# A change to a kernel

A Trainium2 kernel in Tile for eight cores. Each change is traced through the code before it is run; then its result is given, and at the end why.

## The reference

~~~python
import numpy as np
import jax
import jax.numpy as jnp
def _softmax(x, axis=-1):
    return jax.nn.softmax(x, axis=axis)
def _gelu(x):
    return jax.nn.gelu(x, approximate=True)
def _silu(x):
    return jax.nn.silu(x)
def _sigmoid(x):
    return jax.nn.sigmoid(x)
def _layernorm(x, axis=-1, eps=1e-05):
    m = jnp.mean(x, axis=axis, keepdims=True)
    v = jnp.var(x, axis=axis, keepdims=True)
    return (x - m) / jnp.sqrt(v + eps)
def _scatter_add(tgt, idx, src, axis=0):
    return tgt.at[idx].add(src)
def _segment_sum(src, seg, n):
    return jax.ops.segment_sum(src, seg, n)
kernel_name = 'mk_sandwich_d1_jaxref_r4_15874d'
def setup_float32(seed: int=0):
    np.random.seed(seed)
    _w = jnp.asarray
    def _L0_attn_setup():
        import jax, jax.numpy as jnp
        import numpy as np
        import math
        D_MODEL = 1024
        NUM_HEADS = 32
        NUM_KV_HEADS = 8
        HEAD_DIM = D_MODEL // NUM_HEADS
        GROUP = NUM_HEADS // NUM_KV_HEADS
        SEQ_LEN = 512
        BATCH = 2
        ROPE_THETA = 10000.0
        def apply_rope(x, start_pos=0):
            b, h, s, hd = x.shape
            inv_freq = 1.0 / ROPE_THETA ** (jnp.arange(0, hd, 2, dtype=jnp.float32) / hd)
            pos = jnp.arange(start_pos, start_pos + s, dtype=jnp.float32)
            ang = pos[:, None] * inv_freq[None, :]
            cos = jnp.cos(ang).astype(x.dtype)
            sin = jnp.sin(ang).astype(x.dtype)
            xr = x[..., 0::2]
            xi = x[..., 1::2]
            out_r = xr * cos - xi * sin
            out_i = xr * sin + xi * cos
            return jnp.stack([out_r, out_i], axis=-1).reshape(b, h, s, hd)
        key = jax.random.key(0)
        ks = jax.random.split(key, 5)
        qkv_dim = HEAD_DIM * (NUM_HEADS + 2 * NUM_KV_HEADS)
        scale = 1.0 / math.sqrt(D_MODEL)
        return {'x': jax.random.normal(ks[0], (BATCH, SEQ_LEN, D_MODEL), jnp.float32), 'w_qkv': jax.random.normal(ks[1], (qkv_dim, D_MODEL), jnp.float32) * scale, 'b_qkv': jax.random.normal(ks[2], (qkv_dim,), jnp.float32) * 0.01, 'w_o': jax.random.normal(ks[3], (D_MODEL, D_MODEL), jnp.float32) * scale, 'b_o': jax.random.normal(ks[4], (D_MODEL,), jnp.float32) * 0.01}
    _L0_attn_in = _L0_attn_setup()
    def _L0_ffn_setup():
        import jax, jax.numpy as jnp
        import numpy as np
        B, S, D_IN, D_OUT = (2, 512, 1024, 1024)
        E, K, R = (8, 2, 16)
        SCALING = 32.0 / 16.0
        key = jax.random.key(0)
        ks = jax.random.split(key, 6)
        x = jax.random.normal(ks[0], (B, S, D_IN), dtype=jnp.float32)
        gate_w = jax.random.normal(ks[1], (E, D_IN), dtype=jnp.float32) * 0.02
        base_w = jax.random.normal(ks[2], (D_OUT, D_IN), dtype=jnp.float32) * 0.02
        base_b = jax.random.normal(ks[3], (D_OUT,), dtype=jnp.float32) * 0.02
        lora_A = jax.random.normal(ks[4], (E, R, D_IN), dtype=jnp.float32) * 0.02
        lora_B = jax.random.normal(ks[5], (E, D_OUT, R), dtype=jnp.float32) * 0.02
        return {'x': x, 'gate_w': gate_w, 'base_w': base_w, 'base_b': base_b, 'lora_A': lora_A, 'lora_B': lora_B}
    _L0_ffn_in = _L0_ffn_setup()
    _d = {'L0_attn_x': _L0_attn_in['x'], 'L0_attn_w_qkv': _L0_attn_in['w_qkv'], 'L0_attn_b_qkv': _L0_attn_in['b_qkv'], 'L0_attn_w_o': _L0_attn_in['w_o'], 'L0_attn_b_o': _L0_attn_in['b_o'], 'L0_ffn_gate_w': _L0_ffn_in['gate_w'], 'L0_ffn_base_w': _L0_ffn_in['base_w'], 'L0_ffn_base_b': _L0_ffn_in['base_b'], 'L0_ffn_lora_A': _L0_ffn_in['lora_A'], 'L0_ffn_lora_B': _L0_ffn_in['lora_B']}
    _x0 = _d['L0_attn_x']
    _d['L0_attn_x'] = jax.random.normal(jax.random.fold_in(jax.random.key(0), 1), (4, 512, 1024), dtype=_x0.dtype)
    del _x0
    return _d
def reference_float32(L0_attn_x, L0_attn_w_qkv, L0_attn_b_qkv, L0_attn_w_o, L0_attn_b_o, L0_ffn_gate_w, L0_ffn_base_w, L0_ffn_base_b, L0_ffn_lora_A, L0_ffn_lora_B):
    def _L0_attn_ref(x, w_qkv, b_qkv, w_o, b_o):
        import jax, jax.numpy as jnp
        import numpy as np
        import math
        D_MODEL = 1024
        NUM_HEADS = 32
        NUM_KV_HEADS = 8
        HEAD_DIM = D_MODEL // NUM_HEADS
        GROUP = NUM_HEADS // NUM_KV_HEADS
        SEQ_LEN = 512
        BATCH = 2
        ROPE_THETA = 10000.0
        def apply_rope(x, start_pos=0):
            b, h, s, hd = x.shape
            inv_freq = 1.0 / ROPE_THETA ** (jnp.arange(0, hd, 2, dtype=jnp.float32) / hd)
            pos = jnp.arange(start_pos, start_pos + s, dtype=jnp.float32)
            ang = pos[:, None] * inv_freq[None, :]
            cos = jnp.cos(ang).astype(x.dtype)
            sin = jnp.sin(ang).astype(x.dtype)
            xr = x[..., 0::2]
            xi = x[..., 1::2]
            out_r = xr * cos - xi * sin
            out_i = xr * sin + xi * cos
            return jnp.stack([out_r, out_i], axis=-1).reshape(b, h, s, hd)
        bs, seq_len, d_model = x.shape
        qkv = x @ w_qkv.T + b_qkv
        q_dim = NUM_HEADS * HEAD_DIM
        kv_dim = NUM_KV_HEADS * HEAD_DIM
        q, k, v = jnp.split(qkv, [q_dim, q_dim + kv_dim], axis=-1)
        q = q.reshape(bs, seq_len, NUM_HEADS, HEAD_DIM).transpose(0, 2, 1, 3)
        k = k.reshape(bs, seq_len, NUM_KV_HEADS, HEAD_DIM).transpose(0, 2, 1, 3)
        v = v.reshape(bs, seq_len, NUM_KV_HEADS, HEAD_DIM).transpose(0, 2, 1, 3)
        q = apply_rope(q, 0)
        k = apply_rope(k, 0)
        k = jnp.repeat(k, GROUP, axis=1)
        v = jnp.repeat(v, GROUP, axis=1)
        scores = jnp.einsum('bhqd,bhkd->bhqk', q, k) / math.sqrt(HEAD_DIM)
        causal = jnp.tril(jnp.ones((seq_len, seq_len), dtype=bool))
        scores = jnp.where(causal[None, None, :, :], scores, jnp.float32(-1e+20))
        attn = jax.nn.softmax(scores, axis=-1)
        out = jnp.einsum('bhqk,bhkd->bhqd', attn, v)
        out = out.transpose(0, 2, 1, 3).reshape(bs, seq_len, d_model)
        return out @ w_o.T + b_o
    def _L0_ffn_ref(x, gate_w, base_w, base_b, lora_A, lora_B):
        import jax, jax.numpy as jnp
        import numpy as np
        B, S, D_IN, D_OUT = (2, 512, 1024, 1024)
        E, K, R = (8, 2, 16)
        SCALING = 32.0 / 16.0
        gate_logits = jnp.einsum('bsd,ed->bse', x, gate_w)
        weights, selected = jax.lax.top_k(gate_logits, K)
        weights = jax.nn.softmax(weights.astype(jnp.float32), axis=2).astype(x.dtype)
        result = jnp.einsum('bsd,od->bso', x, base_w) + base_b
        w_full = jnp.sum(jax.nn.one_hot(selected, E, dtype=x.dtype) * weights[..., None], axis=2)
        low = jnp.einsum('bsd,erd->ebsr', x, lora_A)
        lora_out = jnp.einsum('ebsr,eor,bse->bso', low, lora_B, w_full)
        result = result + SCALING * lora_out
        return result
    x = L0_attn_x
    x = x + _layernorm(_L0_attn_ref(_layernorm(x, axis=-1), L0_attn_w_qkv, L0_attn_b_qkv, L0_attn_w_o, L0_attn_b_o), axis=-1)
    x = x + _layernorm(_L0_ffn_ref(_layernorm(x, axis=-1), L0_ffn_gate_w, L0_ffn_base_w, L0_ffn_base_b, L0_ffn_lora_A, L0_ffn_lora_B), axis=-1)
    return x
_drawn_inputs = setup_float32
def setup_float32(seed=0):
    import zlib
    import numpy as np
    out = dict(_drawn_inputs(seed))
    spreads = {}
    factors = {'L0_ffn_base_b': 3.351}
    for name, (base, spread) in spreads.items():
        noise = np.random.default_rng([zlib.crc32(name.encode()), seed]).standard_normal(out[name].shape)
        drawn = base * np.exp(spread * noise) if base else spread * noise
        out[name] = jnp.asarray(drawn.astype(out[name].dtype))
    for name, factor in factors.items():
        out[name] = (out[name] * factor).astype(out[name].dtype)
    return out
def setup_inputs():
    return {k: jnp.asarray(v).astype(jnp.bfloat16) for k, v in setup_float32(0).items()}
def reference(**inputs):
    out = reference_float32(**{k: v.astype(jnp.float32) for k, v in inputs.items()})
    return jax.tree.map(lambda v: v.astype(jnp.bfloat16), out)
~~~

## The kernel

This version passes the check below.

~~~python
import math
from contextlib import ExitStack
import ml_dtypes
import numpy as np
import concourse.bass as bass
import concourse.tile as tile
from concourse import mybir
from concourse.kernels.custom_comms.operand import DstId, remote_transfer
from concourse.libnrt import (
    PhysicalAddress,
    get_dma_mask_from_physical,
    logical_to_physical_core_id,
)
BF = mybir.dt.bfloat16
F32 = mybir.dt.float32
ACT = mybir.ActivationFunctionType
ALU = mybir.AluOpType
AX = mybir.AxisListType
GROUPS = [list(range(8))]
EPS = 1e-5
def input_shard_spec():
    return {
        "L0_attn_x": (("core_a", "core_b"), None, None),
        "L0_attn_w_o": (("core_a", "core_b", "hbm"), None),
        "L0_ffn_base_w": (("core_a", "core_b", "hbm"), None),
        "L0_ffn_lora_A": (("core_a", "core_b", "hbm"), None, None),
        "L0_ffn_lora_B": (None, ("core_a", "core_b", "hbm"), None),
    }
def _consts():
    p = np.arange(128)
    t = np.arange(512)
    inv = 1.0 / 10000.0 ** (np.arange(0, 32, 2, dtype=np.float32) / 32)
    ang = t[None, :].astype(np.float32) * inv[(p % 32) // 2][:, None]
    cos = np.cos(ang)
    sin = np.sin(ang) * np.where(p % 2 == 0, -1.0, 1.0)[:, None]
    perm = np.zeros((128, 128), np.float32)
    perm[p ^ 1, p] = 1.0
    ident = np.eye(128, dtype=np.float32)
    keep = np.where(p[None, :] >= p[:, None], 3e38, 0.0)
    mask = np.zeros((128, 512), np.float32)
    mask[:, 384:] = np.where(p[None, :] > p[:, None], -1e30, 0.0)
    negsel = np.zeros((128, 128), np.float32)
    negsel[p % 32 == 0, :] = -1.0
    blk = (p[:, None] // 32 == np.arange(4)[None, :]).astype(np.float32)
    ones = np.ones((128, 128), np.float32)
    first = np.concatenate([ident, perm, ones], 1)
    second = np.concatenate([cos, sin, keep, keep, blk, negsel, mask], 1)
    return np.concatenate([first, second], 1).astype(ml_dtypes.bfloat16)
C_ID, C_PERM, C_ONE, C_COS, C_SIN, C_KEEP, C_BLK, C_SEL, C_MASK, C_END = np.cumsum(
    [0, 128, 128, 128, 512, 512, 256, 4, 128, 512]
).tolist()
SAFE = 29.0
def kernel(tc, ins, outs):
    nc = tc.nc
    out = outs[0]
    x = ins["L0_attn_x"]
    w_qkv, b_qkv = ins["L0_attn_w_qkv"], ins["L0_attn_b_qkv"]
    w_o, b_o = ins["L0_attn_w_o"], ins["L0_attn_b_o"]
    gate_w = ins["L0_ffn_gate_w"]
    base_w, base_b = ins["L0_ffn_base_w"], ins["L0_ffn_base_b"]
    lora_A, lora_B = ins["L0_ffn_lora_A"], ins["L0_ffn_lora_B"]
    scale = 1.0 / math.sqrt(32.0)
    of = out.rearrange("b s d -> (b s) d")
    ctab = nc.inline_tensor(_consts(), name="ctab")
    hs_sp = nc.sync.partition_id() % 2
    hs_act = nc.scalar.partition_id() % 2
    with (
        tc.sbuf_pool(name="sb", bufs=1) as sb,
        tc.psum_pool(name="ps", bufs=2) as ps,
        nc.allow_low_precision("bf16 intermediates"),
        nc.allow_non_contiguous_dma("small weights"),
        ExitStack() as es,
        ExitStack() as early,
    ):
        ea = early.enter_context(tc.sbuf_pool(name="ea", bufs=1))
        wk = early.enter_context(tc.sbuf_pool(name="wk", bufs=2))
        nc.scalar.preload_act_table_set("natural_log_exp_and_others")
        xs = ea.tile([128, 4, 1024], BF, name="xs")
        ct = sb.tile([128, C_END], BF, name="ct")
        wq = ea.tile([128, 6, 1024], BF, name="wq")
        wor = ea.tile([128, 1024], BF, name="wor")
        wbs = ea.tile([128, 1024], BF, name="wbs")
        las = ea.tile([16, 1024], BF, name="las")
        lbs = ea.tile([128, 8, 16], BF, name="lbs")
        gws = ea.tile([8, 1024], BF, name="gws")
        brq = ea.tile([1, 768], BF, name="brq")
        brow = ea.tile([1, 512], BF, name="brow")
        borow = sb.tile([1, 2, 1024], BF, name="borow")
        xo = sb.tile([128, 2, 1024], BF, name="xo")
        def load_x(t):
            nc.sync.dma_start(out=xs[:, t, :], in_=x[0, t * 128 : (t + 1) * 128, :])
        nc.scalar.dma_start(out=ct[:, 0:C_COS], in_=ctab[:, 0:C_COS])
        for t in range(4):
            load_x(t)
        for i in range(2):
            nc.scalar.dma_start(
                out=wq[:, 4 + i, :],
                in_=w_qkv[bass.ds(hs_act * 128 + 1024 + 256 * i, 128), :],
            )
        def load_q(g):
            rows = w_qkv[bass.ds(hs_sp * 512, 512), :]
            nc.sync.dma_start(
                out=wq[:, g, :],
                in_=rows.rearrange("(j g d) i -> g j d i", j=4, g=4)[g],
            )
        load_q(0)
        nc.scalar.dma_start(out=ct[:, C_COS:], in_=ctab[:, C_COS:])
        nc.scalar.dma_start(
            out=brq[:, 0:512], in_=b_qkv[bass.ds(hs_act * 512, 512)].unsqueeze(0)
        )
        for i in range(2):
            nc.scalar.dma_start(
                out=brq[:, 512 + 128 * i : 640 + 128 * i],
                in_=b_qkv[bass.ds(hs_act * 128 + 1024 + 256 * i, 128)].unsqueeze(0),
            )
        for g in range(1, 4):
            load_q(g)
        nc.sync.dma_start(out=wor[:], in_=w_o[:, :])
        nc.sync.dma_start(out=wbs[:], in_=base_w[:, :])
        nc.sync.dma_start(out=las[:], in_=lora_A[0, :, :])
        nc.sync.dma_start(out=gws[:], in_=gate_w[:, :])
        nc.sync.dma_start(out=lbs[:], in_=lora_B[:, :, :].rearrange("e o r -> o e r"))
        nc.sync.dma_start(out=borow[:, 0, :], in_=b_o[:].unsqueeze(0))
        nc.sync.dma_start(out=borow[:, 1, :], in_=base_b[:].unsqueeze(0))
        for t in range(2):
            nc.sync.dma_start(
                out=xo[:, t, :], in_=x[0, bass.ds(hs_sp * 256 + t * 128, 128), :]
            )
        ident = ct[:, C_ID : C_ID + 128]
        one128 = ct[0:1, C_ONE : C_ONE + 128]
        expo = sb.tile([128, 2], F32, name="expo")
        nc.gpsimd.memset(expo[:, 0:1], -0.5)
        nc.gpsimd.memset(expo[:, 1:2], -1.0)
        mT = ea.tile([128, 4, 512], BF, name="mT")
        nc.gpsimd.memset(mT[:], 0.0)
        mpad = ea.tile([128, 4, 128], BF, name="mpad")
        nc.gpsimd.memset(mpad[:], 0.0)
        iota = sb.tile([128, 8], F32, name="iota")
        nc.gpsimd.iota(
            iota[:], pattern=[[1, 8]], base=0, channel_multiplier=0,
            allow_small_or_imprecise_dtypes=True,
        )
        nc.gpsimd.tensor_copy(
            out=brow[:].rearrange("p (g j d) -> p g j d", j=4, g=4),
            in_=brq[:, 0:512].rearrange("p (j g d) -> p g j d", j=4, g=4),
        )
        wos = ea.tile([128, 2, 4, 128], BF, name="wos")
        for a in range(2):
            nc.gpsimd.tensor_copy(
                out=wos[:, a, :, :].rearrange("p g (j d) -> p g j d", j=4),
                in_=wor[:, a * 512 : (a + 1) * 512].rearrange(
                    "p (j g d) -> p g j d", j=4, g=4
                ),
            )
        pack_o = ea.tile([128, 1024], BF, name="pack_o")
        pack_f = ea.tile([128, 1280], BF, name="pack_f")
        ag_o = sb.tile([128, 8, 1024], BF, name="ag_o")
        ag_f = sb.tile([128, 8, 1280], BF, name="ag_f")
        xa = [sb.tile([128, 2, 256], BF, name=f"xa{g}") for g in range(4)]
        gath = [sb.tile([128, 7, 1024], BF, name=f"gath{t}") for t in range(2)]
        cc = es.enter_context(
            tc.collective(
                replica_groups=GROUPS,
                shared_outs=[ag_o[:], ag_f[:]]
                + [a[:] for a in xa]
                + [a[:] for a in gath],
                sems=8,
            )
        )
        s_ago, s_agf = cc.sems[0:2]
        s_xa, s_out = cc.sems[2:6], cc.sems[6:8]
        def mm(o, l, r, start=True, stop=True):
            nc.tensor.matmul(o, l, r, start=start, stop=stop, skip_group_check=True)
        def ln_stats(halves, name):
            st = wk.tile([128, 2, 6], F32, name="st_" + name)
            for i, h in enumerate(halves):
                nc.vector.bn_stats(out=st[:, i, :], in_=h)
            mv = wk.tile([128, 2], F32, name="mv_" + name)
            nc.vector.bn_aggr(out=mv[:], in_=st[:].rearrange("p a b -> p (a b)"))
            rs = wk.tile([128, 2], F32, name="rs_" + name)
            nc.gpsimd.tensor_scalar_add(rs[:, 0:1], mv[:, 1:2], EPS)
            nc.gpsimd.tensor_tensor(
                out=rs[:, 1:2], in0=rs[:, 0:1], in1=expo[:, 0:1], op=ALU.pow
            )
            return mv[:, 0:1], rs[:, 1:2]
        xT = ea.tile([128, 8, 512], BF, name="xT")
        for t in range(4):
            mean, rstd = ln_stats([xs[:, t, 0:512], xs[:, t, 512:1024]], "ln1")
            xl = wk.tile([128, 1024], BF, name="xl")
            nc.vector.tensor_scalar(
                out=xl[:], in0=xs[:, t, :], scalar1=mean, scalar2=rstd,
                op0=ALU.subtract, op1=ALU.mult,
            )
            pt = ps.tile([128, 8, 128], BF, name="pt", tag="t")
            for kt in range(8):
                nc.tensor.transpose(
                    pt[:, kt, :], xl[:, kt * 128 : (kt + 1) * 128], ident
                )
            if t % 2:
                nc.scalar.copy(out=xT[:, :, t * 128 : (t + 1) * 128], in_=pt[:])
            else:
                nc.vector.tensor_copy(out=xT[:, :, t * 128 : (t + 1) * 128], in_=pt[:])
        wqT = [ea.tile([128, 8, 128], BF, name=f"wqT{i}") for i in range(6)]
        def turn(src, dst, eng):
            pt = ps.tile([128, 8, 128], BF, name="pt", tag="t")
            for kt in range(8):
                nc.tensor.transpose(pt[:, kt, :], src(kt), ident)
            if eng == "act":
                nc.scalar.copy(out=dst, in_=pt[:])
            else:
                nc.vector.tensor_copy(out=dst, in_=pt[:])
        def turn_q(i, eng):
            turn(lambda kt: wq[:, i, kt * 128 : (kt + 1) * 128], wqT[i][:], eng)
        for i in (4, 0, 5):
            turn_q(i, "act")
        pb = ps.tile([128, 5], F32, name="pb", tag="o")
        one1 = ct[0:1, C_ONE : C_ONE + 1]
        for g in range(4):
            mm(pb[:, g : g + 1], brow[:, g * 128 : (g + 1) * 128], one1)
        mm(pb[:, 4:5], brq[:, 512:640], one1)
        bcol = sb.tile([128, 5], F32, name="bcol")
        nc.vector.tensor_copy(out=bcol[:], in_=pb[:])
        qk = [ea.tile([128, 512], BF, name=f"qk{g}") for g in range(5)]
        sq = [ea.tile([128, 512], BF, name=f"sq{g}") for g in range(5)]
        cosT, sinT = ct[:, C_COS : C_COS + 512], ct[:, C_SIN : C_SIN + 512]
        def project(g, eng):
            pq = ps.tile([128, 512], F32, name="pq", tag="t")
            for kt in range(8):
                mm(pq[:], wqT[g][:, kt, :], xT[:, kt, :], kt == 0, kt == 7)
            qb = wk.tile([128, 512], BF, name="qb")
            if eng == "act":
                nc.scalar.activation(
                    out=qb[:], in_=pq[:], func=ACT.Identity, bias=bcol[:, g : g + 1]
                )
            else:
                nc.vector.tensor_scalar(
                    out=qb[:], in0=pq[:], scalar1=bcol[:, g : g + 1], scalar2=None,
                    op0=ALU.add,
                )
            pr = ps.tile([128, 512], F32, name="pr", tag="t")
            mm(pr[:], ct[:, C_PERM : C_PERM + 128], qb[:])
            nc.gpsimd.tensor_mul(out=sq[g][:], in0=qb[:], in1=qb[:])
            t1 = wk.tile([128, 512], BF, name="t1")
            nc.vector.tensor_mul(out=t1[:], in0=qb[:], in1=cosT)
            t2 = wk.tile([128, 512], BF, name="t2")
            nc.vector.tensor_mul(out=t2[:], in0=pr[:], in1=sinT)
            nc.vector.tensor_add(out=qk[g][:], in0=t1[:], in1=t2[:])
        project(4, "act")
        project(0, "act")
        vs = ea.tile([128, 4, 128], BF, name="vs")
        pv = ps.tile([128, 4, 128], F32, name="pv", tag="o")
        for t in range(4):
            mm(pv[:, t, :], one128, brq[:, 640:768], True, False)
            for kt in range(8):
                mm(
                    pv[:, t, :], xT[:, kt, t * 128 : (t + 1) * 128], wqT[5][:, kt, :],
                    False, kt == 7,
                )
        nc.vector.tensor_copy(out=vs[:], in_=pv[:])
        kT = qk[4]
        aT = [ea.tile([128, 2, 256], BF, name=f"aT{g}") for g in range(4)]
        def row_max(g):
            m32 = wk.tile([128, 4, 4], F32, name="m32")
            for qt in range(4):
                w = (qt + 1) * 128
                for j in range(4):
                    js = slice(32 * j, 32 * j + 32)
                    s = ps.tile([128, 512], F32, name="s", tag="t")
                    mm(s[:, 0:w], qk[g][js, qt * 128 : w], kT[js, 0:w])
                    junk = wk.tile([128, 512], BF, name="junk")
                    nc.vector.tensor_tensor_reduce(
                        out=junk[:, 0:w], in0=s[:, 0:w],
                        in1=ct[:, C_MASK + 512 - w : C_MASK + 512],
                        scale=1.0, scalar=-3e38, op0=ALU.add, op1=ALU.max,
                        accum_out=m32[:, qt, j : j + 1],
                    )
            nc.gpsimd.tensor_copy(
                out=mpad[:].rearrange("p q (j r) -> p q j r", j=4)[:, :, :, 0],
                in_=m32[:],
            )
            pm = ps.tile([128, 512], BF, name="pm", tag="t")
            for qt in range(4):
                nc.tensor.transpose(
                    pm[:, qt * 128 : (qt + 1) * 128], mpad[:, qt, :], ident
                )
            nc.vector.tensor_copy(out=mT[:, g, :], in_=pm[:])
        def attend(g, use_max):
            po = ps.tile([128, 512], F32, name="po", tag="o")
            pz = ps.tile([128, 512], F32, name="pz", tag="o")
            for kt in range(4):
                q0 = kt * 128
                w = 512 - q0
                for jp in range(2):
                    st = ps.tile([128, 2, 512], F32, name="st", tag="big")
                    for jj in range(2):
                        j = jp * 2 + jj
                        js = slice(32 * j, 32 * j + 32)
                        mm(
                            st[:, jj, 0:w], kT[js, q0 : q0 + 128], qk[g][js, q0:512],
                            True, not use_max,
                        )
                        if use_max:
                            mm(
                                st[:, jj, 0:w], ct[js, C_SEL : C_SEL + 128],
                                mT[js, g, q0:512], False, True,
                            )
                    pT = wk.tile([128, 2, 512], BF, name="pT", bufs=6)
                    nc.scalar.activation(
                        out=pT[:, :, 0:w], in_=st[:, :, 0:w], func=ACT.Exp, scale=scale
                    )
                    nc.vector.tensor_tensor(
                        out=pT[:, :, 0:128], in0=pT[:, :, 0:128],
                        in1=ct[:, C_KEEP : C_KEEP + 256].rearrange(
                            "p (a b) -> p a b", a=2
                        ),
                        op=ALU.min,
                    )
                    for jj in range(2):
                        j = jp * 2 + jj
                        js = slice(32 * j, 32 * j + 32)
                        mm(po[js, q0:512], vs[:, kt, js], pT[:, jj, 0:w], kt == 0, kt == 3)
                        mm(
                            pz[js, q0:512], ct[:, C_ONE : C_ONE + 32], pT[:, jj, 0:w],
                            kt == 0, kt == 3,
                        )
            zs = wk.tile([128, 512], F32, name="zs", bufs=1)
            nc.vector.tensor_copy(out=zs[:], in_=pz[:])
            rz = wk.tile([128, 512], F32, name="rz", bufs=1)
            nc.gpsimd.tensor_tensor(
                out=rz[:], in0=zs[:], in1=expo[:, 1:2].to_broadcast([128, 512]),
                op=ALU.pow,
            )
            nc.vector.tensor_mul(
                out=aT[g][:].rearrange("p h t -> p (h t)"), in0=po[:], in1=rz[:]
            )
        turn(
            lambda i: wos[:, i // 4, i % 4, :],
            pack_o[:].rearrange("p (a b) -> p a b", a=8), "dve",
        )
        cc.remote_dma_broadcast_einops(
            ag_o[:], pack_o[:], remote_sem=s_ago, repeat="R p f -> S p R f"
        )
        turn(
            lambda kt: wbs[:, kt * 128 : (kt + 1) * 128],
            pack_f[:, 0:1024].rearrange("p (a b) -> p a b", a=8), "dve",
        )
        pt = ps.tile([128, 8, 128], BF, name="pt", tag="t")
        for kt in range(8):
            nc.tensor.transpose(
                pt[:, 0, kt * 16 : (kt + 1) * 16],
                las[:, kt * 128 : (kt + 1) * 128], ident[0:16, 0:16],
            )
            nc.tensor.transpose(
                pt[:, 2, kt * 8 : (kt + 1) * 8],
                gws[:, kt * 128 : (kt + 1) * 128], ident[0:8, 0:8],
            )
        nc.tensor.transpose(pt[:, 1, :], lbs[:].rearrange("p e r -> p (e r)"), ident)
        nc.vector.tensor_copy(
            out=pack_f[:, 1024:1280], in_=pt[:, 0:2, :].rearrange("p a b -> p (a b)")
        )
        gT = sb.tile([128, 8, 8], BF, name="gT")
        nc.vector.tensor_copy(
            out=gT[:].rearrange("p a b -> p (a b)"), in_=pt[:, 2, 0:64]
        )
        cc.remote_dma_broadcast_einops(
            ag_f[:], pack_f[:], remote_sem=s_agf, repeat="R p f -> S p R f"
        )
        cc.wait_inc(s_ago, 16, acquire=[ag_o[:]])
        cc.wait_inc(s_agf, 16, acquire=[ag_f[:]])
        attend(0, False)
        for g in range(1, 4):
            turn_q(g, "dve")
            project(g, "dve")
        pn = ps.tile([128, 5, 4, 4], F32, name="pn", tag="t")
        for g in range(5):
            for t in range(4):
                mm(
                    pn[:, g, t, :], sq[g][:, t * 128 : (t + 1) * 128],
                    ct[:, C_BLK : C_BLK + 4],
                )
        n2 = sb.tile([128, 2], BF, name="n2")
        nc.vector.tensor_reduce(
            out=n2[:, 0:1], in_=pn[:, 0:4, :, :].rearrange("p a b c -> p (a b c)"),
            axis=AX.X, op=ALU.max,
        )
        nc.vector.tensor_reduce(
            out=n2[:, 1:2], in_=pn[:, 4, :, :].rearrange("p b c -> p (b c)"),
            axis=AX.X, op=ALU.max,
        )
        pn2 = ps.tile([1, 2, 128], BF, name="pn2", tag="t")
        for i in range(2):
            nc.tensor.transpose(pn2[:, i, :], n2[:, i : i + 1], ident)
        nm = sb.tile([1, 2], F32, name="nm")
        nc.vector.tensor_reduce(out=nm[:], in_=pn2[:], axis=AX.X, op=ALU.max)
        bound = sb.tile([1, 1], F32, name="bound")
        nc.vector.tensor_mul(out=bound[:], in0=nm[:, 0:1], in1=nm[:, 1:2])
        flag = sb.tile([1, 1], mybir.dt.int32, name="flag")
        nc.vector.tensor_scalar(
            out=flag[:], in0=bound[:], scalar1=(SAFE / scale) ** 2, scalar2=None,
            op0=ALU.is_gt,
        )
        unsafe = nc.values_load(flag[:], min_val=0, max_val=1)
        with tc.If(unsafe > 0):
            for g in range(4):
                row_max(g)
            attend(0, True)
        def exchange(g):
            for arm in tc.SwitchCoreId([mybir.EngineType.Pool], n=128):
                rank = arm.logical % 8
                base = arm.logical - rank
                taken, transfers = 0, []
                for half in range(2):
                    dst = logical_to_physical_core_id(
                        base + (rank & ~1) + half, arm.node_id_4, trn_type="TRN2"
                    )
                    free = get_dma_mask_from_physical(arm.pa.phys, dst) & ~taken
                    mine = [e for e in range(16) if free >> e & 1][:8]
                    mask = sum(1 << e for e in mine)
                    taken |= mask
                    pa = PhysicalAddress.from_phys(dst)
                    transfers.append(
                        remote_transfer(
                            dst_ids=[DstId(rid=pa.rid, pnc=pa.pnc)],
                            dma_engine_mask=mask,
                            remote_sem=s_xa[g].sem,
                            src=aT[g][:, half, :],
                            dst=xa[g][:, rank & 1, :],
                        )
                    )
                cc.remote_dma_fused(transfers)
            cc.wait_inc(s_xa[g], 16, acquire=[xa[g][:]])
        def halves(tag):
            if tag == "t":
                return [ps.tile([128, 512], F32, name=f"ph{n}", tag="t")[:] for n in range(2)]
            b = ps.tile([128, 2, 512], F32, name="pbig", tag="big")
            return [b[:, n, :] for n in range(2)]
        def wo_bias(py):
            for n in range(2):
                mm(py[n], one128, borow[:, 0, n * 512 : (n + 1) * 512], True, False)
        def wo_part(py, t, g):
            for n in range(2):
                for a in range(2):
                    kt = a * 4 + g
                    mm(
                        py[n].rearrange("p (r o) -> p r o", r=4),
                        xa[g][:, a, t * 128 : (t + 1) * 128],
                        ag_o[:, 4 * n : 4 * n + 4, kt * 128 : (kt + 1) * 128],
                        False, g == 3 and a == 1,
                    )
        def post(py, t):
            mean1, rstd1 = ln_stats(py, "lny")
            x1 = wk.tile([128, 1024], F32, name="x1")
            for n in range(2):
                ns = slice(n * 512, (n + 1) * 512)
                nc.vector.scalar_tensor_tensor(
                    out=x1[:, ns], in0=py[n], scalar=rstd1, in1=xo[:, t, ns],
                    op0=ALU.mult, op1=ALU.add,
                )
            sh = wk.tile([128, 3], F32, name="sh")
            nc.gpsimd.tensor_mul(out=sh[:, 0:1], in0=mean1, in1=rstd1)
            mean, rstd = ln_stats([x1[:, 0:512], x1[:, 512:1024]], "ln2")
            xl2 = wk.tile([128, 1024], BF, name="xl2")
            nc.vector.tensor_scalar(
                out=xl2[:], in0=x1[:], scalar1=mean, scalar2=rstd,
                op0=ALU.subtract, op1=ALU.mult,
            )
            pt = ps.tile([128, 8, 128], BF, name="pt", tag="o")
            for kt in range(8):
                nc.tensor.transpose(
                    pt[:, kt, :], xl2[:, kt * 128 : (kt + 1) * 128], ident
                )
            x2T = wk.tile([128, 8, 128], BF, name="x2T")
            nc.scalar.copy(out=x2T[:], in_=pt[:])
            pl = ps.tile([128, 136], F32, name="pl", tag="o")
            for kt in range(8):
                mm(pl[:, 128:136], x2T[:, kt, :], gT[:, kt, :], kt == 0, kt == 7)
            for kt in range(8):
                mm(
                    pl[:, 0:128].rearrange("p (e r) -> p e r", e=8), x2T[:, kt, :],
                    ag_f[:, :, 1024 + kt * 16 : 1024 + kt * 16 + 16], kt == 0, kt == 7,
                )
            lg = wk.tile([128, 8], F32, name="lg")
            nc.vector.tensor_copy(out=lg[:], in_=pl[:, 128:136])
            mx = wk.tile([128, 8], F32, name="mx")
            nc.vector.max(out=mx[:], in_=lg[:])
            ix = wk.tile([128, 8], mybir.dt.uint32, name="ix")
            nc.vector.max_index(out=ix[:], in_max=mx[:], in_values=lg[:])
            ixf = wk.tile([128, 2], F32, name="ixf")
            nc.vector.tensor_copy(out=ixf[:], in_=ix[:, 0:2])
            gsc = wk.tile([128, 4], F32, name="gsc")
            nc.vector.tensor_sub(out=gsc[:, 0:1], in0=mx[:, 1:2], in1=mx[:, 0:1])
            nc.scalar.activation(out=gsc[:, 1:2], in_=gsc[:, 0:1], func=ACT.Exp)
            nc.vector.tensor_scalar(
                out=gsc[:, 2:3], in0=gsc[:, 1:2], scalar1=0.5, scalar2=0.5,
                op0=ALU.mult, op1=ALU.add,
            )
            w12 = wk.tile([128, 2], F32, name="w12")
            nc.vector.reciprocal(out=w12[:, 0:1], in_=gsc[:, 2:3])
            nc.vector.tensor_mul(out=w12[:, 1:2], in0=w12[:, 0:1], in1=gsc[:, 1:2])
            wf = wk.tile([128, 2, 8], F32, name="wf")
            for i in range(2):
                nc.vector.tensor_scalar(
                    out=wf[:, i, :], in0=iota[:], scalar1=ixf[:, i : i + 1],
                    scalar2=w12[:, i : i + 1], op0=ALU.is_equal, op1=ALU.mult,
                )
            wf2 = wk.tile([128, 8], F32, name="wf2")
            nc.vector.tensor_add(out=wf2[:], in0=wf[:, 0, :], in1=wf[:, 1, :])
            hs = wk.tile([128, 8, 16], BF, name="hs")
            nc.vector.tensor_mul(
                out=hs[:], in0=pl[:, 0:128].rearrange("p (e r) -> p e r", e=8),
                in1=wf2[:].unsqueeze(2).to_broadcast([128, 8, 16]),
            )
            pf = halves("big")
            for n in range(2):
                ns = slice(n * 512, (n + 1) * 512)
                rs = slice(4 * n, 4 * n + 4)
                o3 = pf[n].rearrange("p (r o) -> p r o", r=4)
                mm(pf[n], one128, borow[:, 1, ns], True, False)
                for kt in range(8):
                    mm(o3, x2T[:, kt, :], ag_f[:, rs, kt * 128 : (kt + 1) * 128], False, False)
            ph = ps.tile([128, 128], BF, name="ph", tag="o")
            nc.tensor.transpose(ph[:], hs[:].rearrange("p e r -> p (e r)"), ident)
            hT = wk.tile([128, 128], BF, name="hT")
            nc.scalar.copy(out=hT[:], in_=ph[:])
            for n in range(2):
                mm(
                    pf[n].rearrange("p (r o) -> p r o", r=4), hT[:],
                    ag_f[:, 4 * n : 4 * n + 4, 1152:1280], False, True,
                )
            mean2, rstd2 = ln_stats(pf, "lnf")
            nc.gpsimd.tensor_mul(out=sh[:, 1:2], in0=mean2, in1=rstd2)
            nc.gpsimd.tensor_scalar(
                out=sh[:, 2:3], in0=sh[:, 1:2], scalar1=sh[:, 0:1], scalar2=-1.0,
                op0=ALU.add, op1=ALU.mult,
            )
            ob = wk.tile([128, 1024], BF, name="ob")
            on = wk.tile([128, 1024], F32, name="on")
            for n in range(2):
                ns = slice(n * 512, (n + 1) * 512)
                nc.vector.scalar_tensor_tensor(
                    out=on[:, ns], in0=pf[n], scalar=rstd2, in1=x1[:, ns],
                    op0=ALU.mult, op1=ALU.add,
                )
                nc.scalar.activation(
                    out=ob[:, ns], in_=on[:, ns], func=ACT.Identity, bias=sh[:, 2:3]
                )
            for arm in tc.SwitchCoreId(
                [mybir.EngineType.Pool, mybir.EngineType.SP], n=128
            ):
                rank = arm.logical % 8
                if rank:
                    dst = logical_to_physical_core_id(
                        arm.logical - rank, arm.node_id_4, trn_type="TRN2"
                    )
                    pa = PhysicalAddress.from_phys(dst)
                    cc.remote_dma_fused(
                        [
                            remote_transfer(
                                dst_ids=[DstId(rid=pa.rid, pnc=pa.pnc)],
                                dma_engine_mask=get_dma_mask_from_physical(
                                    arm.pa.phys, dst
                                ),
                                remote_sem=s_out[t].sem,
                                src=ob[:],
                                dst=gath[t][:, rank - 1, :],
                            )
                        ]
                    )
                else:
                    senders = (
                        logical_to_physical_core_id(
                            arm.logical + r, arm.node_id_4, trn_type="TRN2"
                        )
                        for r in range(1, 8)
                    )
                    cc.wait_inc(
                        s_out[t],
                        sum(
                            bin(get_dma_mask_from_physical(p, arm.pa.phys)).count("1")
                            for p in senders
                        ),
                        acquire=[gath[t][:]],
                    )
                    nc.sync.dma_start(out=of[t * 128 : (t + 1) * 128, :], in_=ob[:])
                    nc.sync.dma_start(
                        out=of[256:, :].rearrange("(r t p) d -> t p r d", r=7, t=2)[t],
                        in_=gath[t][:],
                    )
        exchange(0)
        py0 = halves("t")
        wo_bias(py0)
        for g in range(1, 4):
            attend(g, True)
            exchange(g)
            wo_part(py0, 0, g - 1)
        wo_part(py0, 0, 3)
        py1 = halves("big")
        wo_bias(py1)
        for g in range(4):
            wo_part(py1, 1, g)
        early.close()
        wk = late = es.enter_context(
            tc.sbuf_pool(name="late", bufs=2, reuse_waits="tile")
        )
        post(py0, 0)
        post(py1, 1)
~~~

## The check

Each version is built for the chip and then run in the instruction-level simulator with its race detector on. The run must end, and the outputs must be finite and agree with the reference within bounds. A version can fail by a data race, a semaphore race, a deadlock, NaN or inf, wrong values, a read of memory that it has not written, or a refusal by the build. The simulator fills memory that was never written with NaN and refuses most reads of bytes that still belong to an earlier tile. Tile gives a tile its slot at its first write; tiles of one tag take their slots in the order in which the code first writes them, while other ready work may be reordered; a deadlock over slots is found when the kernel is built.

## Change 1, to the kernel above

~~~diff
--- before.py
+++ after.py
@@ -49,7 +49,7 @@
 C_ID, C_PERM, C_ONE, C_COS, C_SIN, C_KEEP, C_BLK, C_SEL, C_MASK, C_END = np.cumsum(
     [0, 128, 128, 128, 512, 512, 256, 4, 128, 512]
 ).tolist()
-SAFE = 29.0
+SAFE = 63.0
 def kernel(tc, ins, outs):
     nc = tc.nc
     out = outs[0]
@@ -213,7 +213,7 @@
             turn(lambda kt: wq[:, i, kt * 128 : (kt + 1) * 128], wqT[i][:], eng)
         for i in (4, 0, 5):
             turn_q(i, "act")
-        pb = ps.tile([128, 5], F32, name="pb", tag="o")
+        pb = ps.tile([128, 5], F32, name="pb", tag="t")
         one1 = ct[0:1, C_ONE : C_ONE + 1]
         for g in range(4):
             mm(pb[:, g : g + 1], brow[:, g * 128 : (g + 1) * 128], one1)
@@ -247,8 +247,9 @@
             nc.vector.tensor_add(out=qk[g][:], in0=t1[:], in1=t2[:])
         project(4, "act")
         project(0, "act")
-        vs = ea.tile([128, 4, 128], BF, name="vs")
-        pv = ps.tile([128, 4, 128], F32, name="pv", tag="o")
+        vs = ea.tile([128, 4, 4, 33], BF, name="vs")
+        nc.gpsimd.memset(vs[:, :, :, 32], 1.0)
+        pv = ps.tile([128, 4, 128], F32, name="pv", tag="t")
         for t in range(4):
             mm(pv[:, t, :], one128, brq[:, 640:768], True, False)
             for kt in range(8):
@@ -256,7 +257,9 @@
                     pv[:, t, :], xT[:, kt, t * 128 : (t + 1) * 128], wqT[5][:, kt, :],
                     False, kt == 7,
                 )
-        nc.vector.tensor_copy(out=vs[:], in_=pv[:])
+        nc.vector.tensor_copy(
+            out=vs[:, :, :, 0:32], in_=pv[:].rearrange("p t (j d) -> p t j d", j=4)
+        )
         kT = qk[4]
         aT = [ea.tile([128, 2, 256], BF, name=f"aT{g}") for g in range(4)]
         def row_max(g):
@@ -285,8 +288,8 @@
                 )
             nc.vector.tensor_copy(out=mT[:, g, :], in_=pm[:])
         def attend(g, use_max):
-            po = ps.tile([128, 512], F32, name="po", tag="o")
-            pz = ps.tile([128, 512], F32, name="pz", tag="o")
+            po = ps.tile([128, 2, 512], F32, name="po", tag="o", bufs=1)
+            po = po[:, :, 0:264].rearrange("p h (t j e) -> p h t j e", t=2, j=4)
             for kt in range(4):
                 q0 = kt * 128
                 w = 512 - q0
@@ -317,21 +320,30 @@
                     )
                     for jj in range(2):
                         j = jp * 2 + jj
-                        js = slice(32 * j, 32 * j + 32)
-                        mm(po[js, q0:512], vs[:, kt, js], pT[:, jj, 0:w], kt == 0, kt == 3)
-                        mm(
-                            pz[js, q0:512], ct[:, C_ONE : C_ONE + 32], pT[:, jj, 0:w],
-                            kt == 0, kt == 3,
-                        )
-            zs = wk.tile([128, 512], F32, name="zs", bufs=1)
-            nc.vector.tensor_copy(out=zs[:], in_=pz[:])
-            rz = wk.tile([128, 512], F32, name="rz", bufs=1)
-            nc.gpsimd.tensor_tensor(
-                out=rz[:], in0=zs[:], in1=expo[:, 1:2].to_broadcast([128, 512]),
-                op=ALU.pow,
-            )
-            nc.vector.tensor_mul(
-                out=aT[g][:].rearrange("p h t -> p (h t)"), in0=po[:], in1=rz[:]
+                        for qt in range(kt, 4):
+                            mm(
+                                po[:, qt // 2, qt % 2, j, 0:33],
+                                pT[:, jj, (qt - kt) * 128 : (qt - kt + 1) * 128],
+                                vs[:, kt, j, :],
+                                kt == 0 and j == 0 and qt % 2 == 0, kt == qt,
+                            )
+            rz = wk.tile([128, 4, 4], F32, name="rz")
+            am = wk.tile([128, 4, 4, 32], BF, name="am")
+            pa = ps.tile([128, 4, 128], BF, name="pa", tag="t")
+            for h in range(2):
+                hs = slice(2 * h, 2 * h + 2)
+                nc.vector.reciprocal(out=rz[:, hs, :], in_=po[:, h, :, :, 32])
+                nc.vector.tensor_mul(
+                    out=am[:, hs, :, :], in0=po[:, h, :, :, 0:32],
+                    in1=rz[:, hs, :].unsqueeze(3).to_broadcast([128, 2, 4, 32]),
+                )
+            for qt in range(4):
+                nc.tensor.transpose(
+                    pa[:, qt, :], am[:, qt, :, :].rearrange("p j d -> p (j d)"), ident
+                )
+            nc.vector.tensor_copy(
+                out=aT[g][:].rearrange("p h t -> p (h t)"),
+                in_=pa[:].rearrange("p a b -> p (a b)"),
             )
         turn(
             lambda i: wos[:, i // 4, i % 4, :],
@@ -430,9 +442,9 @@
                 cc.remote_dma_fused(transfers)
             cc.wait_inc(s_xa[g], 16, acquire=[xa[g][:]])
         def halves(tag):
-            if tag == "t":
-                return [ps.tile([128, 512], F32, name=f"ph{n}", tag="t")[:] for n in range(2)]
-            b = ps.tile([128, 2, 512], F32, name="pbig", tag="big")
+            b = ps.tile(
+                [128, 2, 512], F32, name="pbig", tag=tag, bufs=1 if tag == "o" else 2
+            )
             return [b[:, n, :] for n in range(2)]
         def wo_bias(py):
             for n in range(2):
@@ -464,20 +476,20 @@
                 out=xl2[:], in0=x1[:], scalar1=mean, scalar2=rstd,
                 op0=ALU.subtract, op1=ALU.mult,
             )
-            pt = ps.tile([128, 8, 128], BF, name="pt", tag="o")
+            pt = ps.tile([128, 8, 128], BF, name="pt", tag="t")
             for kt in range(8):
                 nc.tensor.transpose(
                     pt[:, kt, :], xl2[:, kt * 128 : (kt + 1) * 128], ident
                 )
             x2T = wk.tile([128, 8, 128], BF, name="x2T")
             nc.scalar.copy(out=x2T[:], in_=pt[:])
-            pl = ps.tile([128, 136], F32, name="pl", tag="o")
+            pl = ps.tile([128, 136], F32, name="pl", tag="t")
             for kt in range(8):
                 mm(pl[:, 128:136], x2T[:, kt, :], gT[:, kt, :], kt == 0, kt == 7)
             for kt in range(8):
                 mm(
                     pl[:, 0:128].rearrange("p (e r) -> p e r", e=8), x2T[:, kt, :],
-                    ag_f[:, :, 1024 + kt * 16 : 1024 + kt * 16 + 16], kt == 0, kt == 7,
+                    ag_f[:, :, 1024 + kt * 16 : 1024 + kt * 16 + 16], False, kt == 7,
                 )
             lg = wk.tile([128, 8], F32, name="lg")
             nc.vector.tensor_copy(out=lg[:], in_=pl[:, 128:136])
@@ -518,7 +530,7 @@
                 mm(pf[n], one128, borow[:, 1, ns], True, False)
                 for kt in range(8):
                     mm(o3, x2T[:, kt, :], ag_f[:, rs, kt * 128 : (kt + 1) * 128], False, False)
-            ph = ps.tile([128, 128], BF, name="ph", tag="o")
+            ph = ps.tile([128, 128], BF, name="ph", tag="t")
             nc.tensor.transpose(ph[:], hs[:].rearrange("p e r -> p (e r)"), ident)
             hT = wk.tile([128, 128], BF, name="hT")
             nc.scalar.copy(out=hT[:], in_=ph[:])
@@ -587,14 +599,14 @@
                         in_=gath[t][:],
                     )
         exchange(0)
-        py0 = halves("t")
-        wo_bias(py0)
         for g in range(1, 4):
             attend(g, True)
             exchange(g)
-            wo_part(py0, 0, g - 1)
-        wo_part(py0, 0, 3)
-        py1 = halves("big")
+        py0 = halves("big")
+        wo_bias(py0)
+        for g in range(4):
+            wo_part(py0, 0, g)
+        py1 = halves("o")
         wo_bias(py1)
         for g in range(4):
             wo_part(py1, 1, g)
~~~

### Trace

1. Hunks in order.
 - `SAFE` 29 to 63: threshold of `flag`.
 - `pb`: tag "o" to "t".
 - `vs`: [128,4,4,33], Pool memset of column 32; `pv` to tag "t".
 - `vs` copy: fills columns 0:32 of each head.
 - `po`: [128,2,512] F32, tag "o", `bufs=1`, viewed as (h,t,j,33); `pz` gone.
 - PV products: `pT` becomes stationary, `vs` moving; then `rz`, `am`, `pa` (tag "t"), and a copy into `aT`. `zs` and the Pool pow are gone.
 - `halves`: always one two-bank tile, tag "big" (2) or "o" (1).
 - `post`: `pt`, `pl`, `ph` to "t"; the lora matmul's start becomes False.
 - Tail: `py0` in "big" after all attends, `py1` in "o".

2. PSUM space. Tag "t" tiles are at most 2 KiB: `[128, 8, 128]` BF and `[128, 512]` F32, so two slots give 2 banks. Tag "o" holds one 4 KiB tile, 2 banks. Tag "big" is 2 x 2 = 4 banks. The total is 8 of 8. The diff moves `pb`, `pv`, `pt`, `pl` and `ph`, and only `po` and `pbig` remain there, both with `bufs=1`.

3. SAFE. Does exp overflow at 63? exp(63) is about 2.3e27; 512 such terms stay near 1e30, inside bf16 and fp32 range, and below `keep` at 3e38. The smallest normaliser is near exp(-63), 4e-28, whose reciprocal is also finite. The flag compares squared norms with (63/0.1768)^2, about 127000. Layernormed rows and weights of variance 1/1024 give q and k squared norms near 32, with a product of a few thousand, so neither threshold sends this data into the If.

4. `vs`. Bytes 0:32 of each head come from `out=vs[:, :, :, 0:32]`, byte column 32 from `nc.gpsimd.memset(vs[:, :, :, 32], 1.0)`, an SBUF write legal for Pool. All 33 columns are written before the first read in `attend`. Column j*32+d of `pv` maps to (j,d), the same head as the old `js` slice.

5. Shapes of the product. Stationary `pT[:, jj, (qt - kt) * 128 : ...]` is keys x 128 queries, moving `vs[:, kt, j, :]` is keys x 33, output 128 x 33. `pT` column 0 is query kt*128, so the offset (qt-kt)*128 is query qt*128. Trips: kt=0 covers qt 0..3 with w=512; kt=2 covers qt 2,3 with w=256; kt=3 covers qt 3 with w=128. No read goes past w. Column 32 collects the sum of the same masked bf16 weights.

6. Written bits in `po`. Bank h holds 2*4*33=264 floats. Only `kt == 0 and j == 0 and qt % 2 == 0` starts: qt=0 for bank 0 and qt=2 for bank 1. The Trainium skill's PSUM page says such a matmul clears the bits over the whole 2 KiB bank on the quadrants written; M=128 covers all four. Then qt=1, j=0 finds clear bits and overwrites; j=1..3 likewise; kt=1 onwards finds set bits and adds. No later start enters either bank. All 264 columns are written: qt=0 only at kt=0, qt=3 at kt 0..3.

7. Could a product overtake the start? The `ALU.min` writes only `pT[:, :, 0:128]`, so (kt=0, qt=1, j=0) reads columns finished by the exp alone, while (qt=0, j=0) needs the min. If qt=1 went first, the start would clear its bits and the kt=1 term would replace its sum. Dependencies on PSUM are kept by bank within a tensor, and a pair of TensorE writes gets queue order, so qt=1 follows the qt=0 write of the same bank. The two starts concern separate banks. This rests on bank-granular order, and is the point most worth doubt.

8. Normalisation. `rz[:, hs, :]` and `po[:, h, :, :, 32]` are both [128,2,4]. `tensor_mul` has one PSUM input and one SBUF broadcast, with three free dims at most, and a bf16 SBUF output. Both are VectorE, which may read PSUM. They wait on the bank's PE writes; DVE working on bank 0 while PE fills bank 1 touches different banks.

9. Transposes. `am[:, qt]` flattens to (j d)=128 columns; `pa[:, qt, :]` is (j d) x queries, bf16 in and out. Four 256-byte parts fill 1 KiB of one bank. The copy to `aT` gives columns (h t)=qt*128+q, the layout that `src=aT[g][:, half, :]` and `wo_part` expect.

10. `pl`. The gate group starts at kt=0 in columns 128:136, clearing the bank. The lora products then overwrite columns 0:128 at kt=0 and add at kt 1..7. Both wait on `x2T`; same-bank order puts the gate first. Its stop has no effect on the bits.

11. Slots. In `attend`, "t" is held by nothing else now that `py0` has left it; `pa` needs one. The next `po` waits for the multiply of the previous `po`, which needs nothing later. At the tail `py0` holds one "big" slot, `pf` of post 0 the other; `pf` of post 1 takes `py0`'s slot, released once `x1` is formed. `py1` takes "o" after attend 3. On "t", `ph` follows `pt`, the next `pt` follows `pl`, the next `pl` follows `ph`; each predecessor's readers come earlier in the code. No cycle results.

12. Moved reads. `wo_part(py0, 0, g)` now follows every exchange, each with `cc.wait_inc(s_xa[g], 16, acquire=[xa[g][:]])`. No increment or wait was altered, and no removed instruction carried one written by hand. SBUF shrinks: `zs` and `rz` freed 4 KiB, while `am` x 2, `rz` x 2 and `vs` add just over 2 KiB.

13. Weighing. No step ends in a fault. The riskiest access is the set of start=False products into a bank cleared once; the expression `kt == 0 and j == 0 and qt % 2 == 0`, first in code order for each bank, closes it provided same-bank PE order holds. If it did not, a sum in `po` could lose its `kt` 0 term. The forecast is a pass.

Verdict before the run: it passes the check (chance of passing: 80 in 100).

### Result

The version passed the check.

## Why change 1 passed

A near version gave wrong values:

~~~text
AssertionError: relative error 4.532315e-01 > 2e-2
assert 0.4532315270524236 < 0.02
~~~

From that version to this one:

~~~diff
--- before.py
+++ after.py
@@ -325,5 +325,6 @@
                                 po[:, qt // 2, qt % 2, j, 0:33],
                                 pT[:, jj, (qt - kt) * 128 : (qt - kt + 1) * 128],
-                                vs[:, kt, j, :], kt == 0, kt == qt,
+                                vs[:, kt, j, :],
+                                kt == 0 and j == 0 and qt % 2 == 0, kt == qt,
                             )
             rz = wk.tile([128, 4, 4], F32, name="rz")
@@ -489,5 +490,5 @@
                 mm(
                     pl[:, 0:128].rearrange("p (e r) -> p e r", e=8), x2T[:, kt, :],
-                    ag_f[:, :, 1024 + kt * 16 : 1024 + kt * 16 + 16], kt == 0, kt == 7,
+                    ag_f[:, :, 1024 + kt * 16 : 1024 + kt * 16 + 16], False, kt == 7,
                 )
             lg = wk.tile([128, 8], F32, name="lg")
~~~

The delicate place is `po`. Each 2 KiB bank holds eight 33-column sums, two query tiles by four heads, accumulated over `kt`. The rule comes from the PSUM page of the Trainium skill: a start clears the written bits, not the data, over the whole bank on every quadrant written, and a later non-start matmul overwrites where the bit is clear.

The line `kt == 0 and j == 0 and qt % 2 == 0, kt == qt,` gives one start per bank, at `qt` 0 and `qt` 2. Every other sum's first matmul finds clear bits and overwrites; later ones add.

The near version had `vs[:, kt, j, :], kt == 0, kt == qt,`, so eight starts hit each bank. Only the last sum started, `j` 3 with `qt` 1 or `qt` 3, kept its bits. At `kt` 1 the other sums of `qt` 1 to 3 overwrote their `kt` 0 part, numerators and column-32 normalisers alike; `qt` 0 has only `kt` 0 and survived. The result stayed finite, which fits `relative error 4.532315e-01 > 2e-2`.

The kernel before the change was protected because each head had its own quadrant and `po[js, q0:512]` at `kt` 0 covered all 512 columns.

The trace in hindsight. The forecast was right. Step 6 decided it: one start per bank, 264 floats each, no later start in either bank. The near version's wrong values confirm that this flag is what matters: its other differing line, the start on the lora products in `pl`, stood in the kernel before the change, which passed, and it clears only bits of gate sums that are already complete.

No step's conclusion is false; step 4 says bytes 0:32 and byte column 32 where the code has bf16 columns of two bytes each.

Step 7 rested on same-bank order between TensorE writes, which it flagged as the point most worth doubt. The pass settles that for the simulator's schedule only; a chip was not run. Step 3 rested on estimated norms for `flag`, and the pass does not show which way the branch went. The other counts stand: 8 banks in step 2, `w` values in step 5, and 2208 bytes added against 4 KiB freed in step 12.

To carry over. When a change packs several accumulation groups that are open at once into one PSUM bank on the same quadrants, check that only the first matmul issued in that bank sets start and that the groups use disjoint columns, because each further start makes unfinished groups lose their earlier terms.
